# A change to a kernel

A Trainium2 kernel in raw Bass. Each change is traced through the code before it is run; then its result is given, and at the end why.

## The inputs

From the reference program:

~~~python
kernel_name = 'mk_decoder_preln_d1_seqx_r4_e7ee21'
~~~

The reference program's inputs, by name, type and shape:

~~~text
x: float32 [4, 1024, 256]
ctx_1024: float32 [4, 77, 256]
mask_BxSxS2_ik0: int32 [4, 1024, 77]
L0_attn_qkv_w: float32 [768, 256]
L0_attn_qkv_b: float32 [768]
L0_attn_out_w: float32 [256, 256]
L0_attn_out_b: float32 [256]
L0_xattn_Wq: float32 [256, 256]
L0_xattn_bq: float32 [256]
L0_xattn_Wk: float32 [256, 256]
L0_xattn_bk: float32 [256]
L0_xattn_Wv: float32 [256, 256]
L0_xattn_bv: float32 [256]
L0_xattn_Wo: float32 [256, 256]
L0_xattn_bo: float32 [256]
L0_ffn_index_b: int32 [512]
L0_ffn_index_t: int32 [512]
L0_ffn_sw1: float32 [128, 256]
L0_ffn_sb1: float32 [128]
L0_ffn_sw2: float32 [128, 256]
L0_ffn_sb2: float32 [128]
L0_ffn_sw3: float32 [256, 128]
L0_ffn_sb3: float32 [256]
L0_ffn_s_ln_g: float32 [128]
L0_ffn_s_ln_b: float32 [128]
L0_ffn_sg_w: float32 [1, 256]
L0_ffn_sg_b: float32 [1]
L0_ffn_eg_w: float32 [8, 256]
L0_ffn_eg_b: float32 [8]
L0_ffn_exp_bias: float32 [8]
L0_ffn_ew1: float32 [8, 128, 256]
L0_ffn_eb1: float32 [8, 128]
L0_ffn_ew2: float32 [8, 128, 256]
L0_ffn_eb2: float32 [8, 128]
L0_ffn_ew3: float32 [8, 256, 128]
L0_ffn_eb3: float32 [8, 256]
L0_ffn_sel_ln_g: float32 [128]
L0_ffn_sel_ln_b: float32 [128]
~~~

## The kernel

This version passes the check below. Parts that the changes do not touch are left out, as marked.

~~~python
from collections import namedtuple
from contextlib import ExitStack
import concourse.bass as bass
from concourse import mybir
F32 = mybir.dt.float32
BF16 = mybir.dt.bfloat16
I32 = mybir.dt.int32
U32 = mybir.dt.uint32
ALU = mybir.AluOpType
ACT = mybir.ActivationFunctionType
P = 128
NB, S, D = 4, 1024, 256
TPB = S // P
NT = NB * TPB
# ... lines 15 to 21 left out
NE = 8
MT = 512 // P
# ... lines 24 to 28 left out
GT = 4
NG = NT // GT
# ... lines 31 to 35 left out
NMG = -(-NBLK // GT)
LAST = NG + NMG - 1
def wait(eng, sem, value):
    if value > 0:
        eng.wait_ge(sem, value)
def decoder_block(nc, A):
    ctx = ExitStack()
    with ctx:
# ... lines 44 to 73 left out
        ln_g = sb("ln_g", [P, 2])
# ... lines 75 to 79 left out
        we_3 = sb("we_3", [P, NE, D])
        be_12 = sb("be_12", [NE, 2 * HF])
        be_3 = sb("be_3", [NE, D])
# ... lines 83 to 85 left out
        lnb_cols = sb("lnb_cols", [P, NE, NE])
        idx_b = sb("idx_b", [P, MT], I32)
        idx_t = sb("idx_t", [P, MT], I32)
        idx_u = sb("idx_u", [P, MT], U32)
# ... lines 90 to 158 left out
        g_x2, g_of, hg, hgt_, g_a = (wide_[:, n:n + 1024].rearrange("p (m d) -> p m d", m=MT)
# ... lines 160 to 169 left out
        g_wide = sb("g_wide", [P, P])
# ... lines 171 to 213 left out
        bank = [ctx.enter_context(nc.psum_tensor(f"bank{i}", [P, 512], F32)) for i in range(4)]
# ... lines 215 to 217 left out
        x_in = [sem(f"x_in{g}") for g in range(NG)]
        mask_in = [sem(f"mask_in{g}") for g in range(2)]
        rows_stored = [sem(f"rows_stored{g}") for g in range(NG)]
        out_stored = sem("out_stored")
        (t1_done, qk_done, v_done, s_done, ktr_done, st_done, t2_done, sc_done, num_done, den_done, ptr_done,
# ... lines 223 to 225 left out
        (s_copied, h1_ready, h1t_ready, ktok_ready, qpar_ready, h2t_ready, exp_done, pt_ready, rdx_ready,
         rdt_ready, prep_act, h3_ready, h3t_ready, hx_ready, th_ready) = (
            sem(f"act_{n}") for n in ("s", "h1", "h1t", "ktok", "qpar", "h2t", "exp", "pt", "rdx", "rdt",
                                      "prep", "h3", "h3t", "hx", "th"))
        (x1_ready, x2_ready, stat_done, mv_ready, s_masked, qk_ready, qkc_ready, ksum_ready, state_ready,
         v_ready, max_done, nmx_ready, attn_ready, den_ready, rden_ready, rsum_done, xmask_ready, prep_dve,
# ... lines 232 to 243 left out
        (idx_ready, cols_ready, g_stat, g_agg, logit_ready, gate_chain, onehot_ready, pair_ready, be3_ready, w3e_ready,
# ... lines 245 to 254 left out
        gathered, gathered_out = sem("gathered"), sem("gathered_out")
        gathered_ys = [sem(f"gathered_ys{m}") for m in range(MT)]
        scattered = sem("scattered")
        x_v = A["x"].rearrange("(g j p) d -> g p j d", p=P, j=GT)
        mask_v = A["mask"].rearrange("(g j p) k -> g p j k", p=P, j=NT // 2)
        out_v = A["out"].rearrange("(g j p) d -> g p j d", p=P, j=GT)
        rows = A["rows"].rearrange("n (a d) -> (n a) d", a=2)[0:NT * P, :]
        rows_v = rows.rearrange("(t p) d -> t p d", p=P)
        rows_2 = A["rows"].rearrange("n (a d) -> (n a) d", a=2)
# ... lines 264 to 274 left out
        def is_group(n):
            return 0 <= n < NG
        def is_moe(n):
            return NG <= n <= LAST
# ... lines 279 to 283 left out
        def _(sp):
            def load(dst, src, done):
                sp.dma_start(dst, src).then_inc(done, 16)
            def wide(name, n=P):
                return A[name].partition_broadcast(n)
            def chunks(name):
                return A[name].rearrange("(c p) n -> p c n", p=P)
            load(x[:, 0:GT, :], x_v[0], x_in[0])
            load(ident[:, :], A["ident"], ident_in)
            load(b_qk[:, :], A["b_qk"], b_qkv_in)
# ... lines 294 to 297 left out
            load(b_xqkv[:, :, :], A["b_xqkv"], w_x_in)
# ... lines 299 to 301 left out
            for c in range(2):
                load(b_12[:, c:c + 1], A["b_12"].rearrange("(c p o) -> c p o", p=P, o=1)[c], w_ffn_in)
            load(w_3[:, :], A["w_3"], w_ffn_in)
            load(b_3[:, :], wide("b_3"), w_ffn_in)
            load(ln_g[:, :], A["ln_g"], w_ffn_in)
            load(ln_b[:, :], A["ln_b"], w_ffn_in)
            for g in range(3, NG):
                load(x[:, g * GT:(g + 1) * GT, :], x_v[g], x_in[g])
            sp.wait_ge(x1_ready, 1)
            load(we_12[:, :, :, :], A["we_12"].rearrange("e (c p) n -> p e c n", p=P), w_moe_in)
            load(we_3[:, :, :], A["we_3"].rearrange("e p n -> p e n"), w_moe_in)
            load(be_12[:, :], A["be_12"], w_moe_in)
            load(be_3[:, :], A["be_3"], w_moe_in)
# ... lines 315 to 317 left out
            load(idx_b[:, :], A["idx_b"], w_moe_in)
            load(idx_t[:, :], A["idx_t"], w_moe_in)
            sp.wait_ge(init_pool, 1)
            load(hs_v, zeros[:, :].unsqueeze(1).to_broadcast([P, NBLK, D]), zeroed)
            for t in range(NT):
                sp.wait_ge(x2_ready, t + 1)
                sp.dma_start(rows_v[t], x[:, t, :]).then_inc(rows_stored[t // GT], 16)
            def store_out(g):
                sp.wait_ge(out_ready, GT * (g + 1))
                sp.dma_start(out_v[g], x[:, g * GT:(g + 1) * GT, :]).then_inc(out_stored, 16)
# ... lines 328 to 333 left out
            for g in range(5, NG):
# ... lines 335 to 339 left out
            sp.wait_ge(out_stored, 16 * NG)
            sp.wait_ge(scattered, 16 * MT)
        @block.tensor
        def _(pe):
# ... lines 344 to 357 left out
            def values(t):
# ... lines 359 to 362 left out
                mm.then_inc(v_done, 1)
            def scores(t):
# ... lines 365 to 369 left out
                for ch in range(CH):
                    for par in range(2):
                        for r in range(RG):
                            rows = slice(32 * r, 32 * r + 32)
                            col = (2 * ch + par) * P
                            mm = pe.matmul(sbank[r][:, col:col + P], kt(slot, ch)[rows, tok(t)],
                                           qpar(slot, ch, par)[rows, tok(t)], start=True, stop=True)
                mm.then_inc(s_done, 1)
            def from_state(t):
                slot = (t // GT) % 2
                wait(pe, h1t_ready, min(t + 1 + AHEAD + 1, NT))
                wait(pe, x2_ready, t - 2)
                wait(pe, state_ready, 2 * updates(t - 1) + 2)
                for ch in range(CH):
                    for r in range(RG):
                        rows = slice(32 * r, 32 * r + 32)
                        pe.matmul(bank[3][rows, ch * P:(ch + 1) * P],
                                  state[rows, (t - 1) % 3, ch, :, :].rearrange("p s e -> p (s e)"),
                                  qall(slot, ch)[rows, tok(t)], start=(ch == 0), stop=False, skip_group_check=True)
            def numerators(t):
                wait(pe, h1t_ready, min(t + 1 + AHEAD + 1, NT))
                wait(pe, x2_ready, t - 2)
# ... lines 392 to 404 left out
            def step(pe, i):
# ... lines 406 to 415 left out
                if is_tile(F):
                    wait(pe, x2_ready, i - 3)
                    tr_h1(F, bank[3])
                if g < NG:
# ... lines 420 to 428 left out
                if is_tile(K):
                    wait(pe, qkc_ready, 2 * (K // GT) + 2)
                    wait(pe, rdt_ready, K)
# ... lines 432 to 437 left out
                if is_tile(V):
                    wait(pe, qk_ready, min(4 * NG, 4 * g + i % GT + 1))
# ... lines 440 to 464 left out
                if i >= NT:
                    to_features(pe, i - NT)
                    gate_products(pe, i - NT - 1)
# ... lines 468 to 481 left out
                    for ch in range(CH):
                        mm = transpose(bank[2][:, ch * P:(ch + 1) * P], rdx[:, ch * P:(ch + 1) * P])
                    mm.then_inc(rdt_done, 1)
                if is_tile(B):
                    wait(pe, pt_ready, B + 1)
                    if is_tile(M):
# ... lines 488 to 501 stand in the diff
                pe.wait_ge(w_x_in, 16 * 7)
                pe.wait_ge(qk_ready, 4)
                for n, (w, out) in enumerate(((w_xk, 0), (w_xv, 2))):
                    for fo in range(CH):
                        for ec in range(CH):
                            mm = pe.matmul(sbank[out + fo][:, 0:NB * KX], w[:, ec, fo * P:(fo + 1) * P],
                                           ctx_t[:, ec, :], start=(ec == 0), stop=(ec == CH - 1))
# ... lines 509 to 535 left out
            def to_features(pe, n):
# ... lines 537 to 546 left out
                elif is_moe(n):
                    wait(pe, h3t_ready, 2 * n)
                    pe.wait_ge(hs_loaded[n - NG], 16)
                    for ch in range(CH):
                        for j, b in enumerate(blocks_of(n - NG)):
                            mm = transpose(sbank[ch][:, j * P:(j + 1) * P], hs_in[:, b, ch * P:(ch + 1) * P])
                    mm.then_inc(t3_done, 1)
            def gate_products(pe, n, expert=None):
                if is_group(n):
                    wait(pe, h3t_ready, 2 * (n + 1))
                    wait(pe, th_ready, n)
                    wait(pe, z_ready, n)
                    for blk in range(2):
                        for ch in range(CH):
                            mm = pe.matmul(sbank[2 + blk][:, :], w_12[:, ch, blk * HF:(blk + 1) * HF], h3t[:, n % 2, ch, :],
                                           start=(ch == 0), stop=(ch == CH - 1))
                        mm.then_inc((x1_done, x12_done)[blk], 1)
                elif is_moe(n):
                    k = n - NG
                    wait(pe, h3t_ready, 2 * (n + 1))
                    wait(pe, th_ready, NG)
                    wait(pe, z_ready, NG)
                    wait(pe, mz_ready, 2 * k)
                    for j, b in enumerate(blocks_of(k)):
                        dst = sbank[2 + j // 2][:, (j % 2) * D:(j % 2 + 1) * D]
                        for ch in range(CH):
                            w = we_12[:, bass.ds(expert[b], 1), ch, :].rearrange("p o n -> p (o n)")
                            pe.matmul(dst, h3t[:, n % 2, ch, j * P:(j + 1) * P], w, start=(ch == 0), stop=False)
                        mm = pe.matmul(dst, block_hot[:, b:b + 1].to_broadcast([NE, P]), be_12[:, :], start=False, stop=True)
                        if j == 1:
                            mm.then_inc(mxa_done, 1)
                    mm.then_inc(x12_done, 1)
            def z_features(pe, n):
                if is_moe(n):
                    k = n - NG
                    wait(pe, mz_ready, 2 * (k + 1))
                    wait(pe, zmv_ready, NT)
                    wait(pe, mzt_ready, k)
                    for j, b in enumerate(blocks_of(k)):
                        mm = transpose(bank[0][:, j * P:(j + 1) * P], m_z[:, j, :])
                    mm.then_inc(mztr_done, 1)
            def y_products(pe, n, expert=None):
                if is_group(n):
# ... lines 590 to 596 stand in the diff
                        mm = transpose(bank[0][:, j * P:(j + 1) * P], z_t[:, n % 2, j * P:(j + 1) * P])
                    mm.then_inc(ztr_done, 1)
                    wait(pe, out_ready, GT * n)
                    for j in range(GT):
                        mm = pe.matmul(bank[1 + j // 2][:, (j % 2) * D:(j % 2 + 1) * D], z_t[:, n % 2, j * P:(j + 1) * P],
                                       w_3c[:, :], start=True, stop=True)
                        mm.then_inc(y_done, 1)
                elif is_moe(n):
                    k = n - NG
                    wait(pe, mzt_ready, k + 1)
                    wait(pe, out_ready, NT)
                    wait(pe, ys_ready, GT * k)
                    for j, b in enumerate(blocks_of(k)):
                        w = we_3[:, bass.ds(expert[b], 1), :].rearrange("p o n -> p (o n)")
                        mm = pe.matmul(bank[1 + j // 2][:, (j % 2) * D:(j % 2 + 1) * D], z_t[:, n % 2, j * P:(j + 1) * P],
                                       w, start=True, stop=True)
                        mm.then_inc(y_done, 1)
# ... lines 614 to 631 stand in the diff
                    for ch in range(CH):
                        mm = transpose(bank[3][:, (2 * j + ch) * P:(2 * j + ch + 1) * P],
                                       hg[:, 2 * half + j, ch * P:(ch + 1) * P])
                mm.then_inc(hgt_pe, 1)
            def route_logits(pe):
                pe.wait_ge(hgt_ready, 2)
                for m in range(MT):
# ... lines 639 to 660 left out
            def gathered_bias(pe, half):
                pe.wait_ge(oht_ready, 1)
                wait(pe, ga_ready, 2 * half)
                for j in range(2):
                    mm = pe.matmul(bank[3][:, j * D:(j + 1) * D], onehot_t[:, 2 * half + j, :], be_3[:, :],
# ... lines 666 to 678 left out
            prep(pe)
            pe.wait_ge(init_dve, 3)
            pe.wait_ge(w_attn_in, 16 * 2)
            pe.wait_ge(consts_in, 16 * 4)
            pe.wait_ge(h1t_ready, AHEAD)
            pe.wait_ge(prep_act, 7)
            pe.wait_ge(prep_dve, 6)
# ... lines 686 to 698 stand in the diff
                gate_products(pe, q)
                y_products(pe, q - 1)
                if q == 5:
                    route_ranks(pe)
            onehot_features(pe)
            pe.wait_ge(block_ready, 1)
            expert = [pe.value_load(block_i[0:1, b:b + 1], min_val=0, max_val=NE - 1) for b in range(NBLK)]
            for q in range(7, LAST + 2):
                z_features(pe, q - 1)
                to_features(pe, q + 1)
                gate_products(pe, q, expert)
                y_products(pe, q - 1, expert)
# ... lines 711 to 713 left out
        def _(act):
# ... lines 715 to 732 left out
            def step(act, i):
# ... lines 734 to 741 left out
                        norm_h1(F, nr[:, i - 1, 0:1], rr[:, i - 1, 0:1])
                if is_tile(M):
                    for r in range(2):
                        wait(act, s_done, M + 1)
                        wait(act, num_done, M)
                        copy(flat(s_t[:, r, :, :]), sbank[r][:, :]).then_inc(s_copied, 1)
                if is_tile(B):
# ... lines 749 to 756 stand in the diff
                    evict_h1(F, bank[3])
                if is_tile(K):
                    wait(act, ktr_done, K + 1)
                    wait(act, st_done, updates(K - 1))
                    copy(k_tok[:, K % 2, :], bank[1][:, 0:D]).then_inc(ktok_ready, 1)
                if g < NG and blk >= 2:
                    parities(g, blk - 2)
# ... lines 764 to 770 left out
                    wait(act, px_done, B - 1)
                    copy(prob_t[:, B % 2, :], bank[1][0:KX, 0:P]).then_inc(pt_ready, 1)
                if is_tile(K):
                    wait(act, rden_ready, K + 1)
                    wait(act, rdt_done, K)
                    copy(rdx[:, :].rearrange("p (h e) -> p h e", e=HD),
                         rden[:, K % 2, :].unsqueeze(2).to_broadcast([P, NH, HD])).then_inc(rdx_ready, 1)
# ... lines 778 to 783 stand in the diff
            def prep(act):
                act.wait_ge(w_x_in, 16 * 7)
                for n, (dst, i) in enumerate(((xk_t, 1), (xv_t, 2))):
                    for fo in range(CH):
                        act.wait_ge(prep_pe, 2 * n + fo + 1)
                        act.activation(dst[:, fo, :], sbank[2 * n + fo][:, 0:NB * KX], ACT.Identity,
                                       bias=b_xqkv[:, i, fo:fo + 1]).then_inc(prep_act, 1)
                for eo in range(CH):
                    act.wait_ge(prep_pe, 5 + eo)
                    copy(w_score[:, eo, :], sbank[eo][:, 0:NB * KX]).then_inc(prep_act, 1)
                act.wait_ge(prep_pe, 7)
                copy(c_score[:, :], sbank[2][:, 0:NB * KX]).then_inc(prep_act, 1)
            def norm_h3(G):
                if not is_group(G):
                    return
                for j in range(2):
# ... lines 800 to 805 stand in the diff
                        .then_inc(h3_ready, 1)
            def evict_features(n):
                if is_group(n) or is_moe(n):
                    size = P * (GT if is_group(n) else len(blocks_of(n - NG)))
                    for ch in range(CH):
                        wait(act, t3_done, n + 1)
                        wait(act, x12_done, n - 1)
                        copy(h3t[:, n % 2, ch, 0:size], sbank[ch][:, 0:size]).then_inc(h3t_ready, 1)
            def gates(n):
# ... lines 815 to 821 left out
                elif is_moe(n):
                    k = n - NG
# ... lines 824 to 833 left out
            def evict_z(n):
                if is_moe(n):
                    k = n - NG
# ... lines 837 to 840 left out
            def evict_routed(half):
                act.wait_ge(hgt_pe, half + 1)
                copy(hgt[:, 2 * half:2 * half + 2, :, :].rearrange("p m c n -> p (m c n)"), bank[3][:, :])\
                    .then_inc(hgt_ready, 1)
            act.dma_start(w_qkv[:, :, :], A["w_qkv"].rearrange("(c p) n -> p c n", p=P)).then_inc(w_qkv_in, 16)
            act.dma_start(causal[:, :], A["causal"]).then_inc(consts_in, 16)
            act.dma_start(parity[:, :], A["parity"]).then_inc(consts_in, 16)
            act.dma_start(own_wide[:, :], A["own_head"]).then_inc(consts_in, 16)
            act.dma_start(iota8[:, :], A["iota8"]).then_inc(consts_in, 16)
            act.dma_start(w_out[:, :, :], A["w_out"].rearrange("(c p) n -> p c n", p=P)).then_inc(w_attn_in, 16)
            act.dma_start(b_out[:, :], A["b_out"].partition_broadcast(P)).then_inc(w_attn_in, 16)
# ... lines 852 to 861 left out
            parities(0, 1)
            prep(act)
            for i in range(NT + 4):
                step(act, i)
            for q in range(3, LAST + 2):
                evict_z(q - 1)
                if q == 5:
# ... lines 869 to 879 stand in the diff
                    copy(flat(onehot_t), bank[3][0:NE, 0:MT * P]).then_inc(oht_ready, 1)
                    act.wait_ge(pair_ready, 1)
                    act.activation(pair_e[:, :, :], pair_d[:, :, :], ACT.Exp).then_inc(pair_exp, 1)
        @block.vector
        def _(dve):
            def heads(t):
                return t.rearrange("p (a s e) -> p a s e", s=2, e=HD)
# ... lines 887 to 894 left out
            def v_evict(t):
                wait(dve, v_done, t + 1)
# ... lines 897 to 911 left out
            def new_state(t):
# ... lines 913 to 917 left out
                for par in range(2):
                    own = parity[:, par:par + 1]
                    now = state[:, t % 3, :, par, :]
                    if starts(t):
                        dve.tensor_scalar(now, added[:, :, par, :], own, None, ALU.mult).then_inc(state_ready, 1)
                    else:
                        dve.scalar_tensor_tensor(out=now, in0=added[:, :, par, :], scalar=own,
                                                 in1=state[:, (t - 1) % 3, :, par, :], op0=ALU.mult, op1=ALU.add)\
                            .then_inc(state_ready, 1)
            def step(dve, i):
# ... lines 928 to 938 left out
                if is_tile(X2):
# ... lines 940 to 942 left out
                    dve.scalar_tensor_tensor(out=x[:, X2, :], in0=bank[3][:, 0:D], scalar=rsum[:, X2 % 2:X2 % 2 + 1],
                                             in1=x[:, X2, :], op0=ALU.mult, op1=ALU.add).then_inc(x2_ready, 1)
# ... lines 945 to 951 left out
                for k, t in norms:
                    if k == 0:
                        wait(dve, x_in[t // GT], 16)
                    elif k == 1:
                        wait(dve, x1_ready, t + 1)
                    else:
                        wait(dve, x2_ready, t + 1)
                    wait(dve, mv_ready, i)
                    last = dve.bn_stats(stats[:, k, :], x[:, t, :])
                if norms:
                    last.then_inc(stat_done, 1)
                    wait(dve, stat_done, i + 1)
# ... lines 964 to 972 stand in the diff
                    qk_evict(4 * g + i % GT, bank[0])
                if is_tile(K):
                    wait(dve, den_done, K + 1)
                    wait(dve, rden_ready, K)
                    dve.tensor_scalar(den[:, :], bank[2][:, 0:NH], EPS, None, ALU.max).then_inc(den_ready, 1)
                if is_tile(V):
                    v_evict(V)
# ... lines 980 to 983 left out
                if is_tile(B):
# ... lines 985 to 988 left out
                    dve.tensor_tensor_reduce(sc[:, B % 2, :], bank[1][:, 0:KX], xbias[:, (B // GT) % 2, B % GT, :], 1.0, -LOW,
                                             ALU.add, ALU.max, mx[:, B % 2:B % 2 + 1]).then_inc(max_done, 1)
                if is_tile(K) and (K + 1) % TPB:
                    new_state(K)
                if is_tile(B):
                    wait(dve, max_done, B + 1)
                    dve.tensor_scalar(nmx[:, B % 2:B % 2 + 1], mx[:, B % 2:B % 2 + 1], -XSCALE, None, ALU.mult)\
                        .then_inc(nmx_ready, 1)
                if is_tile(M):
                    wait(dve, num_done, M + 1)
                    wait(dve, rdt_ready, M + 1)
                    wait(dve, out_done, M - 1)
                    dve.tensor_tensor(attn_t[:, M % 2, :, :].rearrange("p c n -> p (c n)"), bank[3][:, 0:D],
                                      rden_t[:, M % 2, :], ALU.mult).then_inc(attn_ready, 1)
                if is_tile(B):
# ... lines 1004 to 1018 stand in the diff
                        sum_keys(g, i % GT - 1)
                    if i % GT == 3:
                        for ch in range(CH):
                            by_queries(g, ch)
            def prep(dve):
                dve.wait_ge(w_x_in, 16 * 7)
# ... lines 1025 to 1029 left out
                dve.tensor_scalar(w_3c[:, :], w_3[:, :], ln_g[:, 0:1], None, ALU.mult).then_inc(prep_dve, 1)
# ... lines 1031 to 1038 left out
                dve.tensor_tensor(w_3c[:, :], w_3c[:, :], sbank[1][:, D:2 * D], ALU.subtract).then_inc(prep_dve, 1)
            def y_evict(n):
                if is_group(n):
                    for j in range(GT):
                        t = GT * n + j
                        wait(dve, y_done, t + 2 - t % 2)
                        wait(dve, zr_ready, n + 1)
                        wait(dve, x2_biased, n + 1)
                        dve.scalar_tensor_tensor(out=x[:, t, :], in0=bank[1 + j // 2][:, (j % 2) * D:(j % 2 + 1) * D],
                                                 scalar=z_r[:, n % 2, j:j + 1], in1=x[:, t, :], op0=ALU.mult, op1=ALU.add)\
                            .then_inc(out_ready, 1)
                elif is_moe(n):
                    k = n - NG
                    for j, b in enumerate(blocks_of(k)):
                        wait(dve, y_done, min(NT + b + 2 - b % 2, NT + NBLK))
                        wait(dve, mr_ready, k + 1)
                        dve.tensor_scalar(ys[:, b, :], bank[1 + j // 2][:, (j % 2) * D:(j % 2 + 1) * D],
                                          m_r[:, k, j:j + 1], None, ALU.mult).then_inc(ys_ready, 1)
            def gated(n):
                if is_group(n):
                    wait(dve, th_ready, n + 1)
                    dve.scalar_tensor_tensor(out=hx, in0=th, scalar=1.0, in1=hx, op0=ALU.add, op1=ALU.mult)\
                        .then_inc(u_ready, 1)
                    wait(dve, x12_done, n + 1)
                    wait(dve, u_ready, n + 1)
                    wait(dve, y_done, GT * (n - 1))
                    dve.scalar_tensor_tensor(out=z_t[:, n % 2, :], in0=sbank[3][:, :], scalar=b_12[:, 1:2], in1=hx,
                                             op0=ALU.add, op1=ALU.mult).then_inc(z_ready, 1)
                elif is_moe(n):
                    k = n - NG
                    for half in range(2):
                        size = min(2, len(blocks_of(k)) - 2 * half)
                        x12 = sbank[2 + half][:, :].rearrange("p (b s n) -> p b s n", b=2, s=2)
                        own = slice(2 * half, 2 * half + size)
                        dve.wait_ge(mth_ready, 2 * k + half + 1)
                        wait(dve, mz_ready, 2 * k + half - 1)
                        dve.scalar_tensor_tensor(out=m_u[:, own, :], in0=m_th[:, own, :], scalar=1.0,
                                                 in1=x12[:, 0:size, 0, :], op0=ALU.add, op1=ALU.mult).then_inc(mu_ready, 1)
                        dve.wait_ge(mu_ready, 2 * k + half + 1)
                        wait(dve, mztr_done, k)
                        wait(dve, mstat_done, GT * k)
                        dve.scalar_tensor_tensor(out=m_z[:, own, :], in0=x12[:, 0:size, 1, :], scalar=0.5,
                                                 in1=m_u[:, own, :], op0=ALU.mult, op1=ALU.mult).then_inc(mz_ready, 1)
                    for j, b in enumerate(blocks_of(k)):
                        wait(dve, mz_ready, 2 * k + j // 2 + 1)
                        wait(dve, mzmv_ready, GT * k)
                        dve.bn_stats(g_zstats[:, j, :], m_z[:, j, :]).then_inc(mstat_done, 1)
                    for j, b in enumerate(blocks_of(k)):
                        wait(dve, mstat_done, b + 1)
                        wait(dve, mve_ready, k)
                        dve.bn_aggr(g_zmv[:, j, :], g_zstats[:, j, :]).then_inc(mzmv_ready, 1)
            def z_variance(n):
                if is_group(n):
                    for j in range(GT):
                        wait(dve, ztr_done, n + 1)
                        wait(dve, zmv_ready, GT * n)
                        dve.bn_stats(z_stats[:, j, :], bank[0][:, j * P:(j + 1) * P]).then_inc(zstat_done, 1)
                    for j in range(GT):
                        wait(dve, zstat_done, GT * n + j + 1)
                        wait(dve, zve_ready, n)
                        dve.bn_aggr(z_mv[:, j, :], z_stats[:, j, :]).then_inc(zmv_ready, 1)
            def at(q):
                y_evict(q - 2)
                gated(q)
                z_variance(q - 1)
            def expert_constants():
                dve.wait_ge(w_moe_in, 16 * 9)
                dve.scalar_tensor_tensor(out=idx_f[:, :], in0=idx_b[:, :], scalar=float(S), in1=idx_t[:, :],
                                         op0=ALU.mult, op1=ALU.add).then_inc(idx_ready, 1)
                dve.tensor_copy(lnb_cols[:, :, :].rearrange("p a b -> p (a b)")[:, 0:NE * NE:NE + 1],
                                ln_b[:, 1:2].to_broadcast([P, NE])).then_inc(cols_ready, 1)
                dve.tensor_scalar(g_wide[:, :], ln_g[:, 1:2].to_broadcast([P, P]), 1.0 / HF, None, ALU.mult)\
                    .then_inc(cols_ready, 1)
                dve.tensor_copy(causal16[:, :], causal[:, :]).then_inc(cols_ready, 1)
                dve.tensor_tensor_scan(iota12[:, :], zero1[:, 0:1].to_broadcast([P, 12]),
                                       one1[:, 0:1].to_broadcast([P, 12]), -1.0, ALU.add, ALU.add).then_inc(cols_ready, 1)
                dve.wait_ge(idx_ready, 1)
                dve.tensor_copy(idx_u[:, :], idx_f[:, :]).then_inc(idx_ready, 1)
                dve.wait_ge(cols_ready, 4)
# ... lines 1118 to 1129 stand in the diff
                    dve.bn_stats(g_stats[:, m, :], g_x2[:, m, :]).then_inc(g_stat, 1)
                for m in range(MT):
                    dve.wait_ge(g_stat, m + 1)
                    dve.bn_aggr(g_mv[:, m, :], g_stats[:, m, :]).then_inc(g_agg, 1)
            def add_gate_bias():
                dve.wait_ge(logit_pe, 1)
                logits = bank[3][:, 0:MT * 16].rearrange("p (m n) -> p m n", m=MT)[:, :, 0:NE + 1]
# ... lines 1137 to 1143 left out
            def choose_experts():
                dve.wait_ge(elog_done, 1)
                then_wait(dve.tensor_scalar(e_log1[:, :, :], e_log[:, :, :], 1.0, None, ALU.add))
                then_wait(dve.reciprocal(score[:, :, :], e_log1[:, :, :]))
                then_wait(dve.tensor_tensor(pick[:, :, :], score[:, :, 0:NE],
                                            b_pick[:, :].unsqueeze(1).to_broadcast([P, MT, NE]), ALU.add))
                for m in range(MT):
                    last = dve.max(best[:, m, :], pick[:, m, :])
                then_wait(last)
                for m in range(MT):
                    last = dve.max_index(best_i[:, m, :], best[:, m, :], pick[:, m, :])
                then_wait(last)
                then_wait(dve.tensor_copy(best_f[:, :], best_i[:, :, 0]))
                then_wait(dve.tensor_tensor(onehot[:, :, :], iota8[:, :].unsqueeze(1).to_broadcast([P, MT, NE]),
                                            best_f[:, :].unsqueeze(2).to_broadcast([P, MT, NE]), ALU.is_equal))
                dve.tensor_copy(onehot16[:, :, :], onehot[:, :, :]).then_inc(onehot_ready, 1)
            def choose_slots():
# ... lines 1161 to 1168 left out
                then_wait(dve.tensor_tensor(base[:, :], end_block[:, :], blocks[:, :], ALU.subtract))
# ... lines 1170 to 1189 left out
            def weigh():
# ... lines 1191 to 1194 left out
                dve.tensor_tensor(pair_d[:, :, :], pair[:, :, :], pair_max[:, :].unsqueeze(2).to_broadcast([P, MT, 2]),
                                  ALU.subtract).then_inc(pair_ready, 1)
            def weights():
# ... lines 1198 to 1203 left out
                for m in range(MT):
                    last = dve.tensor_scalar(g_a[:, m, :], g_x2[:, m, :], one_less[:, m:m + 1], None, ALU.mult)
# ... lines 1206 to 1212 left out
            def add_shared(m):
                dve.wait_ge(gathered_out, 16 * MT)
                dve.wait_ge(ga_ready, m + 1)
                dve.scalar_tensor_tensor(out=g_a[:, m, :], in0=g_of[:, m, :], scalar=mix[:, m, 0:1], in1=g_a[:, m, :],
# ... lines 1217 to 1248 left out
            prep(dve)
            dve.wait_ge(mask_in[0], 16)
            dve.wait_ge(mask_in[1], 16)
            for i in range(NT + 4):
                step(dve, i)
            for q in range(3, LAST + 3):
                if q == 5:
# ... lines 1256 to 1266 stand in the diff
                    weights()
                if q in (8, 9):
                    add_expert_bias(q - 8)
            for m in range(MT):
                add_shared(m)
            for m in range(MT):
                add_expert(m)
        @block.gpsimd
        def _(pool):
# ... lines 1276 to 1290 left out
            def step(pool, i):
# ... lines 1292 to 1304 left out
                    pool.wait_ge(rr_ready, i + 1)
                    pool.tensor_tensor(nr[:, i, :], nm[:, i, :], rr[:, i, :], ALU.mult).then_inc(nr_ready, 1)
                if is_tile(X1):
                    wait(pool, t2_done, X1 - 1)
                    wait(pool, x1_ready, X1 + 1)
                    pool.tensor_scalar(h2[:, X1 % 2, :], x[:, X1, :], nm[:, i, 1:2], rr[:, i, 1:2], ALU.add, ALU.mult)\
                        .then_inc(h2_ready, 1)
# ... lines 1312 to 1318 stand in the diff
                    wait(pool, xmask_ready, G + 1)
                    off = (GT * G // TPB) * KX
                    pool.tensor_tensor(xbias[:, G % 2, :, :], xbias[:, G % 2, :, :],
                                       c_score[:, off:off + KX].unsqueeze(1).to_broadcast([P, GT, KX]), ALU.add)\
                        .then_inc(xbias_ready, 1)
            def norm_h3(G):
                if not is_group(G):
                    return
# ... lines 1327 to 1333 stand in the diff
                    pool.tensor_scalar(h3[:, j, :], x[:, t, :], nm[:, s, 2:3], rr[:, s, 2:3], ALU.add, ALU.mult)\
                        .then_inc(h3_pooled, 1)
            def at(q):
                norm_h3(q + 2)
                if is_group(q):
                    wait(pool, h3_ready, 2 * (q + 1))
                    wait(pool, h3_pooled, 2 * (q + 1))
                    wait(pool, rows_stored[q], 16 * GT)
                    tiles = x[:, GT * q:GT * (q + 1), :]
                    pool.tensor_tensor(tiles, tiles, y_bias[:, :].unsqueeze(1).to_broadcast([P, GT, D]), ALU.add)\
                        .then_inc(x2_biased, 1)
                if is_group(q - 1):
                    G = q - 1
                    wait(pool, zmv_ready, GT * (G + 1))
                    pool.tensor_scalar(z_ve[:, :], z_mv[:, :, 1], LN_EPS, 1.0, ALU.add, ALU.mult).then_inc(zve_ready, 1)
                    pool.wait_ge(zve_ready, G + 1)
                    wait(pool, out_ready, GT * (G - 1))
                    pool.tensor_tensor(z_r[:, G % 2, :], z_ve[:, :], neg_half[:, 0:GT], ALU.pow).then_inc(zr_ready, 1)
                if is_moe(q):
                    k = q - NG
                    size = len(blocks_of(k))
                    pool.wait_ge(mzmv_ready, blocks_of(k).stop)
                    wait(pool, mr_ready, k)
                    pool.tensor_scalar(m_ve[:, 0:size], g_zmv[:, 0:size, 1], LN_EPS, 1.0, ALU.add, ALU.mult)\
                        .then_inc(mve_ready, 1)
                    pool.wait_ge(mve_ready, k + 1)
                    pool.tensor_tensor(m_r[:, k, 0:size], m_ve[:, 0:size], neg_half[:, 0:size], ALU.pow)\
                        .then_inc(mr_ready, 1)
            def gather(m, dst, src, index, done):
                pool.indirect_dma_start(out=dst[:, m, :], out_offset=None, in_=src,
                                        in_offset=bass.IndirectOffsetOnAxis(index[:, m:m + 1], 0)).then_inc(done, 16)
            def normalize_gathered():
# ... lines 1366 to 1371 left out
                for m in range(MT):
                    pool.tensor_scalar(hg[:, m, :], g_x2[:, m, :], g_nm[:, m:m + 1], g_rstd[:, m:m + 1], ALU.add, ALU.mult)\
# ... lines 1374 to 1383 left out
            pool.memset(lnb_cols[:, :, :], 0.0).then_inc(init_pool, 1)
            pool.wait_ge(init_pool, 1)
            chain_first(0, GT)
            chain_first(GT, AHEAD)
            chain_first(AHEAD, AHEAD + 1)
            for h in range(2):
                n = NT // 2
                pool.dma_start(xmask[:, h * n:(h + 1) * n, :], mask_v[h]).then_inc(mask_in[h], 16)
            pool.wait_ge(w_attn_in, 16 * 2)
# ... lines 1393 to 1406 stand in the diff
                if q == 6:
                    pool.wait_ge(slot_ready, 2)
                    pool.wait_ge(zeroed, 16)
# ... lines 1410 to 1419 stand in the diff
            for m in range(MT):
                pool.wait_ge(gout_ready, m + 1)
                pool.indirect_dma_start(out=A["out"], out_offset=bass.IndirectOffsetOnAxis(idx_u[:, m:m + 1], 0),
                                        in_=g_out[:, m, :], in_offset=None).then_inc(scattered, 16)
def kernel(**inputs):
    import numpy as np
    import concourse.bacc as bacc
# ... lines 1427 to 1431 left out
    arrays = {
# ... lines 1433 to 1450 left out
        "ln_g": np.stack([a["L0_ffn_s_ln_g"], a["L0_ffn_sel_ln_g"]], axis=1),
# ... lines 1452 to 1454 left out
        "we_3": t(a["L0_ffn_ew3"]),
        "be_3": a["L0_ffn_eb3"],
# ... lines 1457 to 1469 left out
    A = {k: nc.dram_tensor(f"in_{k}", v.shape, mybir.dt.from_np(v.dtype), kind="ExternalInput").ap()
         for k, v in arrays.items()}
    A["rows"] = nc.dram_tensor("rows", (NB * S, 2 * D), F32, kind="Internal").ap()
    A["out"] = nc.dram_tensor("out_0", (NB * S, D), F32, kind="ExternalOutput").ap()
    decoder_block(nc, A)
    r = run_bass_kernel_spmd(nc, [{f"in_{k}": v for k, v in arrays.items()}], core_ids=[0])
    return r.results[0]["out_0"].reshape(NB, S, D)
~~~

## The check

Each version is built for the chip and then run in the instruction-level simulator with its race detector on. The run must end, and the outputs must be finite and agree with the reference within bounds. A version can fail by a data race, a semaphore race, a deadlock, NaN or inf, wrong values, a read of memory that it has not written, or a refusal by the build. The simulator fills memory that was never written with NaN and refuses most reads of bytes that still belong to an earlier tile.

## Change 1, to the kernel above

~~~diff
--- before.py
+++ after.py
@@ -488,14 +488,6 @@
                         wait(pe, attn_ready, M + 1)
                     pe.matmul(bank[3][:, 0:D], prob_t[:, B % 2, :], w_value[0:KX, B // TPB, :], start=True, stop=True)\
                         .then_inc(px_done, 1)
-                if i == NT:
-                    expert_bias(pe)
-                    expert_means(pe, 0)
-                elif i == NT + 1:
-                    expert_means(pe, 1)
-                    expert_means(pe, 2)
-                elif i == NT + 2:
-                    expert_means(pe, 3)
                 if i >= NT:
                     y_products(pe, i - NT - 2)
             def prep(pe):
@@ -590,7 +582,6 @@
                     wait(pe, x1_ready, NT)
                     wait(pe, rdt_ready, NT)
                     wait(pe, pt_ready, NT)
-                    wait(pe, w3e_ready, 5)
                     wait(pe, z_ready, n + 1)
                     wait(pe, zmv_ready, GT * n)
                     for j in range(GT):
@@ -614,18 +605,18 @@
             def expert_bias(pe):
                 pe.wait_ge(w_moe_in, 16 * 9)
                 pe.wait_ge(cols_ready, 2)
-                wait(pe, rdt_ready, NT)
+                wait(pe, x2_ready, NT)
                 for e in range(NE):
-                    mm = pe.matmul(bank[2][0:NE, 0:D], lnb_cols[:, e, :], we_3[:, e, :], start=(e == 0),
+                    mm = pe.matmul(bank[3][0:NE, 0:D], lnb_cols[:, e, :], we_3[:, e, :], start=(e == 0),
                                    stop=(e == NE - 1))
                 mm.then_inc(be3_pe, 1)
             def expert_means(pe, part):
                 wait(pe, be3_ready, 1)
                 wait(pe, w3e_ready, part)
-                pe.matmul(bank[2][:, :], g_wide[:, :], we_3[:, 2 * part:2 * part + 2, :], start=True, stop=True)\
+                pe.matmul(bank[3][:, :], g_wide[:, :], we_3[:, 2 * part:2 * part + 2, :], start=True, stop=True)\
                     .then_inc(wmean_pe, 1)
             def route_features(pe, half):
-                wait(pe, x2_ready, NT)
+                wait(pe, w3e_ready, 4)
                 wait(pe, hg_ready, 2 * half + 2)
                 wait(pe, hgt_ready, half)
                 for j in range(2):
@@ -686,13 +677,23 @@
             for i in range(NT + 4):
                 step(pe, i)
             for q in (3, 4):
+                if q == 3:
+                    expert_bias(pe)
                 to_features(pe, q + 1)
-                if q == 4:
+                if q == 3:
+                    expert_means(pe, 0)
+                else:
+                    expert_means(pe, 3)
+                gate_products(pe, q)
+                if q == 3:
+                    expert_means(pe, 1)
+                else:
                     route_features(pe, 0)
-                gate_products(pe, q)
-                if q == 4:
+                y_products(pe, q - 1)
+                if q == 3:
+                    expert_means(pe, 2)
+                else:
                     route_features(pe, 1)
-                y_products(pe, q - 1)
             route_logits(pe)
             for q in (5, 6):
                 to_features(pe, q + 1)
@@ -749,8 +750,6 @@
                     wait(act, t2_done, B + 1)
                     wait(act, sc_done, B - 1)
                     copy(flat(h2t[:, B % 2]), bank[1][:, 0:D]).then_inc(h2t_ready, 1)
-                if i == NT:
-                    norm_h3(0)
                 if i >= NT:
                     evict_features(i - NT)
                 if is_tile(F):
@@ -778,6 +777,8 @@
                     wait(act, rdt_done, K + 1)
                     wait(act, attn_ready, K - 1)
                     copy(rden_t[:, K % 2, :], bank[2][:, 0:D]).then_inc(rdt_ready, 1)
+                if i == NT - 2:
+                    norm_h3(0)
                 if i >= NT:
                     norm_h3(i - NT + 1)
                     gates(i - NT - 1)
@@ -800,6 +801,7 @@
                     t = GT * G + j
                     s = t + 4
                     wait(act, nr_ready, s + 1)
+                    wait(act, v_done, NT - GT)
                     wait(act, t3_done, G)
                     wait(act, x2_ready, t + 1)
                     act.activation(h3[:, j, :], x[:, t, :], ACT.Identity, bias=nr[:, s, 2:3], scale=rr[:, s, 2:3])\
@@ -869,11 +871,10 @@
                     act.wait_ge(logit_ready, 1)
                     act.activation(e_log[:, :, :], logit[:, :, :], ACT.Exp, scale=-1.0).then_inc(elog_done, 1)
                 evict_features(q + 1)
-                if q == 4:
-                    evict_routed(0)
                 norm_h3(q + 2)
                 gates(q)
                 if q == 4:
+                    evict_routed(0)
                     evict_routed(1)
                 if q == 7:
                     act.wait_ge(oht_pe, 1)
@@ -964,9 +965,10 @@
                     for k, t in norms:
                         last = dve.bn_aggr(mv[:, i, k, :], stats[:, k, :])
                     last.then_inc(mv_ready, 1)
-                if i % GT == GT - 1 and i // GT < NG:
+                if i % GT == 0 and i // GT < NG:
                     G = i // GT
                     wait(dve, xbias_ready, G - 1)
+                    wait(dve, max_done, GT * (G - 1))
                     dve.tensor_scalar(xbias[:, G % 2, :, :], xmask[:, GT * G:GT * (G + 1), :], 0, -FAR,
                                       ALU.is_equal, ALU.mult).then_inc(xmask_ready, 1)
                 if g < NG:
@@ -1004,15 +1006,8 @@
                     wait(dve, exp_done, B + 1)
                     dve.reciprocal(rsum[:, B % 2:B % 2 + 1], psum_[:, B % 2:B % 2 + 1]).then_inc(rsum_done, 1)
                 if i >= NT:
-                    if i == NT:
+                    if i == NT + 1:
                         expert_constants()
-                        expert_bias()
-                        expert_weights(0)
-                    elif i == NT + 1:
-                        expert_weights(1)
-                        expert_weights(2)
-                    elif i == NT + 2:
-                        expert_weights(3)
                     at(i - NT - 1)
                 if g < NG:
                     if i % GT in (1, 2):
@@ -1118,12 +1113,12 @@
                 dve.tensor_scalar(iota128[:, :], iota12[:, 0:MT], float(P), None, ALU.mult).then_inc(cols_ready, 1)
             def expert_bias():
                 dve.wait_ge(be3_pe, 1)
-                dve.tensor_tensor(be_3[:, :], bank[2][0:NE, 0:D], be_3[:, :], ALU.add).then_inc(be3_ready, 1)
+                dve.tensor_tensor(be_3[:, :], bank[3][0:NE, 0:D], be_3[:, :], ALU.add).then_inc(be3_ready, 1)
             def expert_weights(part):
                 dve.wait_ge(wmean_pe, part + 1)
                 own = we_3[:, 2 * part:2 * part + 2, :].rearrange("p e n -> p (e n)")
-                dve.scalar_tensor_tensor(out=own, in0=own, scalar=ln_g[:, 1:2], in1=bank[2][:, :],
-                                         op0=ALU.mult, op1=ALU.subtract).then_inc(w3e_ready, 1 if part < 3 else 2)
+                dve.scalar_tensor_tensor(out=own, in0=own, scalar=ln_g[:, 1:2], in1=bank[3][:, :],
+                                         op0=ALU.mult, op1=ALU.subtract).then_inc(w3e_ready, 1)
             def gathered_stats():
                 dve.wait_ge(gathered, 16 * MT)
                 for m in range(MT):
@@ -1256,11 +1251,21 @@
                     add_gate_bias()
                 if q == 6:
                     choose_slots()
-                at(q)
+                y_evict(q - 2)
+                if q == 3:
+                    expert_bias()
+                    expert_weights(0)
+                if q == 5:
+                    choose_experts()
+                gated(q)
                 if q == 3:
                     gathered_stats()
-                if q == 5:
-                    choose_experts()
+                    expert_weights(1)
+                if q == 4:
+                    expert_weights(3)
+                z_variance(q - 1)
+                if q == 3:
+                    expert_weights(2)
                 if q == 6:
                     weigh()
                 if q == 7:
@@ -1312,7 +1317,7 @@
                 if is_tile(K):
                     wait(pool, h1_ready, K + 1)
                     pool.tensor_tensor(x[:, K, :], x[:, K, :], b_out[:, :], ALU.add).then_inc(x_biased, 1)
-                if i % GT == GT - 1 and i // GT < NG:
+                if i % GT == 0 and i // GT < NG:
                     G = i // GT
                     if G == 0:
                         pool.wait_ge(prep_act, 7)
@@ -1327,7 +1332,7 @@
                 for j in range(2, GT):
                     t = GT * G + j
                     s = t + 4
-                    wait(pool, v_done, NT)
+                    wait(pool, v_done, NT - GT)
                     wait(pool, nr_ready, s + 1)
                     wait(pool, t3_done, G)
                     wait(pool, x2_ready, t + 1)
@@ -1393,14 +1398,15 @@
             pool.wait_ge(consts_in, 16 * 4)
             for i in range(NT + 4):
                 step(pool, i)
+                if i == NT - 2:
+                    norm_h3(0)
                 if i >= NT:
-                    if i == NT:
-                        norm_h3(0)
+                    if i == NT + 3:
+                        pool.wait_ge(idx_ready, 2)
+                        pool.wait_ge(rows_stored[NG - 1], 16 * GT)
+                        for m in range(MT):
+                            gather(m, g_x2, rows, idx_u, gathered)
                     at(i - NT - 1)
-            pool.wait_ge(idx_ready, 2)
-            pool.wait_ge(rows_stored[NG - 1], 16 * GT)
-            for m in range(MT):
-                gather(m, g_x2, rows, idx_u, gathered)
             for q in range(3, LAST + 1):
                 if q == 4:
                     normalize_gathered()
@@ -1410,10 +1416,11 @@
                     for m in range(MT):
                         pool.indirect_dma_start(out=to_hs, out_offset=bass.IndirectOffsetOnAxis(slot_u[:, m:m + 1], 0),
                                                 in_=hg[:, m, :], in_offset=None).then_inc(placed, 16)
+                if q == LAST:
+                    pool.wait_ge(out_stored, 16 * NG)
+                    for m in range(MT):
+                        gather(m, g_of, A["out"], idx_u, gathered_out)
                 at(q)
-            pool.wait_ge(out_stored, 16 * NG)
-            for m in range(MT):
-                gather(m, g_of, A["out"], idx_u, gathered_out)
             pool.wait_ge(ys_stored, 16 * NMG)
             for m in range(MT):
                 gather(m, g_ys, from_ys, slot_y, gathered_ys[m])
~~~

### Trace

1. The diff in order.
- PE `step`: the `expert_bias`/`expert_means` calls at NT..NT+2 go.
- `y_products`: the wait `w3e_ready, 5` goes.
- PE `expert_bias`/`expert_means`: PSUM bank[2] becomes bank[3], and the wait `rdt_ready, NT` becomes `x2_ready, NT`. `route_features` waits `w3e_ready, 4` instead of `x2_ready, NT`.
- PE q = 3, 4: the expert and routing products are interleaved with to_features, gate_products and y_products.
- ACT: `norm_h3(0)` moves to the end of step NT-2 and gains `v_done, NT - GT`. `evict_routed(0)` moves behind `gates`.
- DVE: the xbias masking moves from i%4==3 to i%4==0 with a new `max_done` wait. `expert_constants` moves to NT+1. Bias and weights move to q = 3, 4 on bank[3], with +1 for every part. `choose_experts` now comes before `gated(5)`.
- Pool: the xbias addition moves to i%4==0, `norm_h3` waits v_done 28, `norm_h3(0)` runs at i=30, the x2 gather precedes at(2), and the out gather precedes at(LAST).

2. Constants: NT=32, NG=8, GT=4. Steps run i=0..35. At i=32..35 PE runs to_features(0..3), gate_products(-1..2) and y_products(-2..1). At q=3, PE runs bias, to_features(4), means0, gate_products(3), means1, y_products(2), means2. At q=4 it runs to_features(5), means3, gate_products(4), route0, y_products(3), route1.

3. Is bank[3] free at `expert_bias`? Its last attention users are px for tile 31 and the DVE read `in0=bank[3][:, 0:D]`, which increments x2_ready. The wait `x2_ready, NT` covers that read. The ACT evictions of h1 from bank[3] were finished earlier: `numerators` waits h1t_ready up to NT. Steps 32..35 print no other late bank[3] writer, and y_products uses banks 0, 1 and 2.

4. Is bank[3] handed over properly between the expert products?
- bias increments be3_pe; DVE reads the bank and increments be3_ready to 1; means0 waits `be3_ready, 1`.
- means0 makes wmean_pe 1; weights(0) reads bank and makes w3e 1; means1 waits for 1.
- means2 waits for 2 and means3 for 3.
- weights(3) makes w3e 4, and route_features(0) waits for 4.

Each PE write thus follows the preceding DVE read. route1 waits `hgt_ready, 1`, the ACT read of the first half.

5. Is we_3 sound? Part p of we_3 is overwritten only after wmean_pe p+1. The bias product reads all of the original we_3 and finishes before be3_pe, which DVE waits for before weights(0). The later moe y_products read we_3 on PE after route_features waited w3e_ready 4. The old total was 5 and its only printed waiter is removed. be_3 is read by gathered_bias after PE has waited be3_ready. lnb_cols and g_wide are covered by `cols_ready, 2`, their two first increments on DVE.

6. Does the removed w3e wait leave bank 2 exposed in y_products? The expert products no longer use bank 2. Its last attention reader is the rden_t copy, and `rdt_ready, NT` remains. Between groups `out_ready, GT * n` guards banks 1 and 2, and zmv_ready guards bank 0.

7. Deadlock at q=3. DVE runs y_evict(1), expert_bias, weights0, gated(3), gathered_stats, weights1, z_variance(2), weights2.
- y_evict(1) needs y_done 8 from PE step 35, zr_ready 2 from pool at(2), and x2_biased 2 from at(1).
- Bias needs only PE's first q=3 product. weights0 needs means0, which follows to_features(4); that needs h3 of group 4, its pooled half from pool at(2).
- gated(3) needs gate_products(3), which lies before means1; means1 needs w3e 1, already given.
- z_variance(2) needs ztr_done 3 from y_products(2), which needs z_ready 3, zmv 8 and out_ready 8, all earlier. weights2 needs means2, right behind.

No cycle is found.

8. Pool at i=35 now blocks on the gather before at(2). `idx_ready, 2` comes from DVE step 33. `rows_stored[7]` needs x2 of tile 31, early in DVE's last steps. DVE up to there needs at(0) and at(1) of itself. Those need ACT gates, PE gate_products(1) and y_products(0), and pool work only through at(1). SP's rows loop prints no wait other than x2_ready. PE step 35 wants to_features(3), whose pooled half is issued in at(1). So the gather does not wait on at(2), and at(2) follows.

9. q=4. PE means3 needs w3e 3 (end of DVE q=3). gate_products(4) needs z_ready 4. DVE runs y_evict(2), gated(4), weights3, z_variance(3). gated(4) needs only ACT gates(4). route0 needs w3e 4 and hg_ready 2, from normalize_gathered on pool before at(4). That needs gathered_stats from q=3. y_products(3) needs zmv 12 and out_ready 12, both present, and z_variance(3) follows it. ACT runs gates(4), then evict_routed(0); route1 waits on that, and evict_routed(1) follows route1. Moving evict_routed(0) behind gates holds no one back, because gate_products(4) precedes route0.

10. q=5. DVE add_gate_bias waits logit_pe, and PE issues route_logits before to_features(6). y_evict(3) needs zr_ready 4, from pool at(4), whose zmv 16 is from DVE q=4. choose_experts waits elog_done; ACT gives it after logit_ready and before evict_features(6). gated(5) then comes after it and nothing in choose_experts needs it.

11. xbias. At i=4G slot G%2 is rewritten. Its last reader is tile 4(G-1)-1, and `max_done, GT * (G - 1)` counts exactly that read. For G=7, the count is 24, meaning tiles 0..23; the slot held group 5, tiles 20..23. That tile index must be issued on DVE before step 4G: X2 norms have s = t+4, and B precedes X2, so B is at least i-4; B = 4G-5 comes by step 4G-1. Pool waits `xmask_ready, G + 1` before adding. At i=0 it waits prep_act 7; ACT's prep runs before its loop, and pool's chain_first and mask DMAs come before. Nothing printed in prep needs pool's step 0. The line where DVE waits for xbias_ready before it reads xbias is left out.

12. h3 at i=30. For G=0, t=0..3 needs x2_ready up to 4 and nr_ready up to 8, long past. v_done 28 needs tile V=27 from PE, and PE needs nothing from h3 before step 32. Which storage h3 overlays is left out. If it is the group slot 0 of h1t, 28 is the count at which group 6's readers are done. The next fill waits `t3_done, G`.

13. The gathers' destinations. g_x2 lies in `wide_`, whose owner is not printed. rows_stored[7] implies x2_ready 32, the end of attention. Dropping the prior at(2) removes the rows_stored[2] wait; groups 3..6 had no printed wait before the gather in the passing version either, so that check accepts this SP pattern, though the Trainium skill on DMA engines says completion is not FIFO per issuing engine. The out gather needs out_stored 128, thus out_ready 32 by y_evict(7) at DVE q=9; this needs pool at(8) at most. It precedes at(10), which only the last ys group needs. SP's ordering of ys stores and output stores is left out; a hang would require that last ys store ahead of store_out(7).

14. Weighing: no fault is found in the printed lines. The riskiest new access is the expert products' use of bank[3], closed by `wait(pe, x2_ready, NT)` on entry and `wait(pe, w3e_ready, 4)` on leaving. Remaining doubt lies in the hidden overlays of h3, g_x2 and g_of, where a race would show first. The forecast is a pass.

Verdict before the run: it passes the check (chance of passing: 76 in 100).

### Result

The version passed the check. It also gave the right result on a Trainium2 chip.

## Why change 1 passed

A near version deadlocked:

~~~text
DeadlockException: Deadlock detected!
simulate(): machine quiescent with 34 timeline(s) still parked — deadlock:
  core 0 I-148: parked on SemWait { wait: SyncWait { sync_type: semaphore, id: 163, ant_name: Some("dve_x2"), wait_mode: sem_ge_imm, wait_value: Some(30), wait_reg: None }, receive_overhead_ns: 0 }
  core 0 I-3435: parked on SemWait { wait: SyncWait { sync_type: semaphore, id: 236, ant_name: Some("pool_g_h3"), wait_mode: sem_ge_imm, wait_value: Some(2), wait_reg: None }, receive_overhead_ns: 29 }
[cut]
~~~

From that version to this one:

~~~diff
--- before.py
+++ after.py
@@ -751,6 +751,4 @@
                     wait(act, sc_done, B - 1)
                     copy(flat(h2t[:, B % 2]), bank[1][:, 0:D]).then_inc(h2t_ready, 1)
-                if i == NT:
-                    norm_h3(0)
                 if i >= NT:
                     evict_features(i - NT)
@@ -780,4 +778,6 @@
                     wait(act, attn_ready, K - 1)
                     copy(rden_t[:, K % 2, :], bank[2][:, 0:D]).then_inc(rdt_ready, 1)
+                if i == NT - 2:
+                    norm_h3(0)
                 if i >= NT:
                     norm_h3(i - NT + 1)
@@ -802,4 +802,5 @@
                     s = t + 4
                     wait(act, nr_ready, s + 1)
+                    wait(act, v_done, NT - GT)
                     wait(act, t3_done, G)
                     wait(act, x2_ready, t + 1)
@@ -871,9 +872,8 @@
                     act.activation(e_log[:, :, :], logit[:, :, :], ACT.Exp, scale=-1.0).then_inc(elog_done, 1)
                 evict_features(q + 1)
-                if q == 4:
-                    evict_routed(0)
                 norm_h3(q + 2)
                 gates(q)
                 if q == 4:
+                    evict_routed(0)
                     evict_routed(1)
                 if q == 7:
@@ -1262,9 +1262,9 @@
                     gathered_stats()
                     expert_weights(1)
+                if q == 4:
+                    expert_weights(3)
                 z_variance(q - 1)
                 if q == 3:
                     expert_weights(2)
-                if q == 4:
-                    expert_weights(3)
                 if q == 6:
                     weigh()
@@ -1333,5 +1333,5 @@
                     t = GT * G + j
                     s = t + 4
-                    wait(pool, v_done, NT)
+                    wait(pool, v_done, NT - GT)
                     wait(pool, nr_ready, s + 1)
                     wait(pool, t3_done, G)
@@ -1399,4 +1399,6 @@
             for i in range(NT + 4):
                 step(pool, i)
+                if i == NT - 2:
+                    norm_h3(0)
                 if i >= NT:
                     if i == NT + 3:
~~~

The easiest thing to lose was the pooled half of group 0's h3. The change deletes Pool's `if i == NT: norm_h3(0)`, while `at(i - NT - 1)` starts at `at(-1)` and so calls `norm_h3(1)` first. The new `if i == NT - 2: norm_h3(0)` keeps tiles 2 and 3 produced.

The near version's shown lines go from `step(pool, i)` straight to `if i >= NT:` with no such call. `norm_h3(1)` waits `t3_done, 1`, which only `to_features(0)` can give. One timeline is parked on `pool_g_h3` at 2, which is likely `h3_pooled`, and likely PE inside `to_features(0)` at step 32; that branch is left out. The other is parked on `dve_x2` at 30, the store loop's `x2_ready, t + 1` for t = 29. This fits PE stopping in step 32 before later attention products. The rule is the code's: an increment that sits behind its own consumer never comes.

The early call comes with a lower wait, `wait(pool, v_done, NT - GT)`, 28, since it now runs at step 30; whether the old 32 would hang there was not run.

The bank[3] products hold by `wait(pe, x2_ready, NT)`, be3_ready and the w3e_ready chain, which end at `wait(pe, w3e_ready, 4)`.

The trace in hindsight. The forecast was right. Steps 3 to 5 and 7 to 9 carried it; step 12 placed `norm_h3(0)` before PE's step 32 but did not say that Pool's call is the only source of group 0's pooled half, the point the near run exposes.

Step 9 is false in "gated(4) needs only ACT gates(4)": `gated` also waits `x12_done, n + 1`, 5, and `y_done, GT * (n - 1)`, 12. PE gives 12 in `y_products(2)` at q = 3 and 5 in `gate_products(4)`, so no cycle follows.

Step 12's overlay of h3 and step 13's `wide_`, store order and `at(10)` rest on left-out lines. The pass shows no race or hang in the simulator, and the chip run gave the right result.

To carry over. When a software pipeline's prologue call is moved or removed, check on each engine that shares the stage that the first group is still produced, and that its call stands before the consumer's first wait and not behind a wait that this consumer feeds.
